# A change to a kernel

A Trainium2 kernel in raw Bass. Each change is traced through the code before it is run; then its result is given, and at the end why.

## The inputs

From the reference program:

~~~python
kernel_name = 'mk_gps_d1_gnn_r8_85d112'
~~~

The reference program's inputs, by name, type and shape:

~~~text
x: float32 [1250, 1024]
src: int32 [40000]
dst: int32 [40000]
L0_gnn_rms_w: float32 [1024]
L0_gnn_W_down: float32 [1024, 256]
L0_gnn_Wl: float32 [256, 256]
L0_gnn_Wr: float32 [256, 256]
L0_gnn_att: float32 [4, 64]
L0_gnn_W_up: float32 [256, 1024]
L0_mix_Wq: float32 [1024, 1024]
L0_mix_bq: float32 [1024]
L0_mix_Wk: float32 [1024, 1024]
L0_mix_bk: float32 [1024]
L0_mix_Wv: float32 [1024, 1024]
L0_mix_bv: float32 [1024]
L0_mix_Wo: float32 [1024, 1024]
L0_mix_bo: float32 [1024]
L0_ffn_gate_w: float32 [512, 1024]
L0_ffn_up_w: float32 [512, 1024]
L0_ffn_down_w: float32 [1024, 512]
L0_ffn_s_in: float32 [1]
L0_ffn_s_in_down: float32 [1]
~~~

## The kernel

This version passes the check below. Parts that the changes do not touch are left out, as marked.

~~~python
from contextlib import ExitStack
import concourse.bass as bass
from concourse import mybir
ALU = mybir.AluOpType
ACT = mybir.ActivationFunctionType
AX = mybir.AxisListType
F32 = mybir.dt.float32
I32 = mybir.dt.int32
BF16 = mybir.dt.bfloat16
F32R = mybir.dt.float32r
ds = bass.ds
N, D = 1250, 1024
E = 40000
HID, HEADS = 256, 4
DH = HID // HEADS
FF = 512
P = 128
KC = D // P
C = 125
NC = N // C
TE = 128
# ... lines 22 to 28 left out
PANELS = D // P
TILES = [(0, 417), (417, 417), (834, 416)]
SLOTS = 5
PERJ = 10
NJ = (NG - 1) // PERJ
# ... lines 34 to 38 left out
assert NC * C == N and NJ * PERJ + 1 == NG and NPAIR <= PB * P
# ... lines 40 to 53 left out
def allocate(nc, ctx):
# ... lines 55 to 57 left out
    k.src_list = nc.dram_tensor("src_list", (ROWS, TE), I32, kind="Internal").ap()
    k.dst_list = nc.dram_tensor("dst_list", (ROWS, TE), I32, kind="Internal").ap()
    k.xl_rows = nc.dram_tensor("xl_rows", (N, XW), F32, kind="Internal").ap()
    k.local_rows = nc.dram_tensor("local_rows", (PB * P, TE), BF16, kind="Internal").ap()
    k.chunk_list = nc.dram_tensor("chunk_list", (PB, P), I32, kind="Internal").ap()
    k.xn_t = sb("xn_t", [P, KC, N])
    k.big = sb("big", [P, NC * D])
# ... lines 65 to 79 left out
    k.bias_qkv = sb("bias_qkv", [P, 3, KC])
    k.part_iota = sb("part_iota", [P, 1])
    k.x_all = k.big[0:C, 0:NC * D].rearrange("p (c f) -> p c f", c=NC)
    k.wo = k.xn_t[:, :, 0:D]
    k.w_tile = k.score[:, :, :].rearrange("p (a i) h -> p a (i h)", a=3)
    k.work = parts[:, PB * P * EXTW:PB * P * EXTW + 3 * 512].rearrange("p (a i) -> p a i", a=3)
    return k
def allocate_late(nc, ctx, k):
    def sb(name, shape, dt=F32):
        return ctx.enter_context(nc.sbuf_tensor(name, shape, dt))
    k.gate_q = sb("gate_q", [P, KC, FF], BF16)
    k.up_q = sb("up_q", [P, KC, FF], BF16)
    k.down_q = sb("down_q", [P, FF // P, D], BF16)
    k.w_scale = sb("w_scale", [P, 4, 3])
    k.gnn_t = sb("gnn_t", [P, 2, N])
def prepare(nc, a, k):
    xn_t, big, ident, ident_b, xr_parts, xl_keep = k.xn_t, k.big, k.ident, k.ident_b, k.xr_parts, k.xl_keep
    self_score, src_idx, dst_local, key_t, chunk_row, att_b = k.self_score, k.src_idx, k.dst_local, k.key_t, k.chunk_row, k.att_b
    kv, bias_qkv, part_iota, src_list, dst_list, xl_rows = k.kv, k.bias_qkv, k.part_iota, k.src_list, k.dst_list, k.xl_rows
    local_rows, chunk_list, x_all = k.local_rows, k.chunk_list, k.x_all
    with ExitStack() as ctx:
        def S(name, shape, dt=F32):
# ... lines 102 to 106 left out
        wd = S("wd", [P, KC, HID])
        wlr = S("wlr", [P, 2, 2 * HID])
        rms_col = S("rms_col", [P, KC])
# ... lines 110 to 183 left out
        with nc.Block() as block:
            @block.sync
            def _(sp):
# ... lines 187 to 193 left out
                sp.dma_start(att_raw[:, :], a["L0_gnn_att"].rearrange("(a h) d -> a (h d)", a=1).to_broadcast([P, HID])).then_inc(s_w, 16)
                for i, name in enumerate(("L0_mix_bq", "L0_mix_bk", "L0_mix_bv")):
                    sp.dma_start(bias_qkv[:, i, :], a[name].rearrange("(k p) -> p k", p=P), allow_slow_non_contiguous=True).then_inc(s_w, 16)
# ... lines 197 to 217 left out
            def _(pool):
# ... lines 219 to 235 left out
                for b in range(PB):
                    for rows, lst in ((rows_d, dst_list), (rows_s, src_list)):
                        nc.gpsimd.indirect_dma_start(
                            out=rows[:, b, :], out_offset=None, in_=lst,
# ... lines 240 to 245 left out
            def _(pe):
# ... lines 247 to 249 left out
                def transposes(c):
# ... lines 251 to 253 left out
                    for kk in range(KC):
                        t = pe.transpose(ps_t[:, c % 2, kk // 4, (kk % 4) * C:(kk % 4) * C + C],
                                         x_all[:, c, kk * P:(kk + 1) * P], ident[0:C, 0:C])
                    t.then_inc(s_tr, 1)
                transposes(0)
                for c in range(NC):
# ... lines 260 to 262 left out
                    if c == 0:
                        pe.wait_ge(s_wd, KC)
# ... lines 265 to 267 left out
                    for kk in range(KC):
                        t = pe.matmul(ps_d[0:C, 0:HID], xn_t[:, kk, C * c:C * c + C], wd[:, kk, :],
                                      start=(kk == 0), stop=(kk == KC - 1))
# ... lines 271 to 274 left out
                    for kk in range(2):
                        t = pe.transpose(ps_s[:, kk * C:(kk + 1) * C], xd[:, kk * P:(kk + 1) * P], ident[0:C, 0:C])
# ... lines 277 to 280 left out
                    for kk in range(2):
                        t = pe.matmul(ps_lr[0:C, :], xd_t[:, kk, :], wlr[:, kk, :], start=(kk == 0), stop=(kk == 1))
# ... lines 283 to 290 left out
            def _(act):
# ... lines 292 to 294 left out
                for c in range(NC):
                    act.wait_ge(s_tr, c + 1)
                    for h in range(2):
                        t = act.activation(xn_t[:, 4 * h:4 * h + 4, C * c:C * c + C],
                                           ps_t[:, c % 2, h, 0:4 * C].rearrange("p (k n) -> p k n", k=4), ACT.Copy)
# ... lines 300 to 305 left out
                    act.activation(xd[:, :], ps_d[0:C, 0:HID], ACT.Copy, scale=rn[:, c:c + 1]).then_inc(s_xd, 1)
# ... lines 307 to 309 left out
                    act.activation(xd_t[:, :, :], ps_s[:, 0:2 * C].rearrange("p (k n) -> p k n", k=2), ACT.Copy).then_inc(s_xdts, 1)
# ... lines 311 to 314 left out
                    act.activation(xl_keep[:, c, 0:HID], ps_lr[0:C, 0:HID], ACT.Copy)
                    act.activation(xr[:, c % 2, :], ps_lr[0:C, HID:], ACT.Copy).then_inc(s_xlr, 1)
                    act.wait_ge(s_xlr, c + 1)
                    act.activation(xr_parts[:, c, 0, :], xr[:, c % 2, :], ACT.Copy).then_inc(s_hi, 1)
            @block.vector
            def _(v):
# ... lines 321 to 330 left out
                for kk in range(KC):
                    v.tensor_scalar(wd[:, kk, :], wd[:, kk, :], rms_col[:, kk:kk + 1], None, ALU.mult).then_inc(s_wd, 1)
# ... lines 333 to 407 left out
def score(nc, a, k):
    chunk_row, xr_parts, src_idx, xl_rows, local_rows = k.chunk_row, k.xr_parts, k.src_idx, k.xl_rows, k.local_rows
    xn_t, kv, bias_qkv, att_b, ident = k.xn_t, k.kv, k.bias_qkv, k.att_b, k.ident
# ... lines 411 to 416 left out
    BATCH = [(0, 4), (4, 4), (8, 2)]
    with ExitStack() as ctx:
# ... lines 419 to 424 left out
        idx_now = sb("idx_now", [P, 2, SLOTS * GP], I32)
        gath = sb("gath", [P, SLOTS, GP, XW])
# ... lines 427 to 430 left out
        wk = sb("wk", [P, KC, P])
        wv = sb("wv", [P, KC, P])
        k_exp = sb("k_exp", [P, 417])
        k_relu = sb("k_relu", [P, 417])
        k_t = sb("k_t", [P, N])
        v_t = sb("v_t", [P, N])
        k_rows = sb("k_rows", [C, NC, P])
        v_rows = sb("v_rows", [C, NC, P])
        w_tile = sb("w_tile", [P, 3, 512])
        ps_x = ps("ps_x", [P, 2, 2, 512])
        ps_m = ps("ps_m", [P, 2, 512])
        ps_t = ps("ps_t", [P, 512])
        s_gath = [sem(f"s_gath{i}") for i in range(SLOTS)]
# ... lines 444 to 451 left out
        s_mix = sem("s_mix")
        s_mfree = sem("s_mfree")
        s_ke = sem("s_ke")
        s_phi = sem("s_phi")
# ... lines 456 to 458 left out
        s_wt = sem("s_wt")
# ... lines 460 to 464 left out
        with nc.Block() as block:
            @block.sync
            def _(sp):
                def local(g, s, j):
                    sp.wait_ge(s_mt, g + 1)
                    sp.dma_start(local_bc[:, s % 2, :], local_flat[:, ds(g * (GP * TE), GP * TE)].to_broadcast([C, GP * TE])
                                 ).then_inc(s_loc[s % 2], 16)
                with sp.Fori(0, NJ) as j:
                    for s in range(PERJ):
                        local(j * PERJ + s, s, j)
                        if s == 0:
                            sp.wait_ge(s_mix, 6 * j + 3)
                            sp.dma_start(wk[:, :, :], wk_dram[:, :, ds(j * P, P)]).then_inc(s_wk, 16)
                        if s == 3:
                            sp.wait_ge(s_mix, 6 * j + 6)
                            sp.dma_start(wv[:, :, :], wv_dram[:, :, ds(j * P, P)]).then_inc(s_wv, 16)
                        if s == 5:
                            sp.wait_ge(s_wm, j + 1)
                            for i in range(3):
                                sp.dma_start(w_tile[:, i, :], w_rows[i][ds(j * P, P), :]).then_inc(s_wt, 16)
# ... lines 485 to 487 left out
            def _(pool):
                nc.gpsimd.memset(v_t[:, :], 0.0).then_inc(s_init, 1)
                nc.gpsimd.memset(k_rows[:, :, :], 0.0).then_inc(s_init, 1)
                def indices(j, half):
                    nc.gpsimd.tensor_copy(idx_now[:, half, :], src_idx[:, ds((2 * j + half) * (SLOTS * GP), SLOTS * GP)]
                                          ).then_inc(s_idx, 1)
                def gather(g, s, j):
# ... lines 495 to 500 left out
                    if s in (0, 5):
                        pool.wait_ge(s_idx, 2 * j + s // SLOTS + 1)
                        pool.nop().then_inc(s_tick, 1)
                    for q in range(GP):
                        nc.gpsimd.indirect_dma_start(
                            out=gath[:, s % SLOTS, q, :], out_offset=None, in_=xl_rows,
                            in_offset=bass.IndirectOffsetOnAxis(
                                ap=idx_now[:, s // SLOTS, (s % SLOTS) * GP + q:(s % SLOTS) * GP + q + 1], axis=0)
                        ).then_inc(s_gath[s % SLOTS], 16)
                indices(0, 0)
                with pool.Fori(0, NJ) as j:
                    for s in range(PERJ):
                        gather(j * PERJ + s, s, j)
                gather(NG - 1, 0, NJ)
            @block.tensor
            def _(pe):
                pe.sem_inc(s_xr, 2)
                pe.sem_inc(s_mix, 6)
                pe.sem_inc(s_t, 1)
                def chunk_of(g, q):
                    return pe.value_load(chunk_row[0:1, ds(g * GP + q, 1)], min_val=0, max_val=NC - 1)
                def target_rows(g, u, cs):
                    pe.wait_ge(s_mt, g + 3)
                    pe.wait_ge(s_z, g + 1)
                    for q in range(GP):
                        for part in range(2):
                            m = pe.matmul(ps_x[:, u, q // 2, (q % 2) * HID:(q % 2 + 1) * HID],
                                          mask_t[:, u, q * TE:(q + 1) * TE],
                                          xr_flat[:, ds(cs[q] * (2 * HID) + part * HID, HID)],
                                          start=(part == 0), stop=(part == 1))
                    m.then_inc(s_xr, 1)
                def panel_slice(j, w, s, first_use, g):
                    cs = []
                    for m in range(MS * s, min(MS * s + MS, 3 * KC)):
                        tile, kk = m // KC, m % KC
                        use = first_use + tile
                        lo, width = TILES[tile]
                        if kk == 0:
                            pe.wait_ge(s_mfree, 6 * j + use + 1)
                        mm = pe.matmul(ps_m[:, use % 2, 0:width], w[:, kk, :], xn_t[:, kk, lo:lo + width],
                                       start=(kk == 0), stop=(kk == KC - 1))
                        if kk == KC - 1:
                            mm.then_inc(s_mix, 1)
# ... lines 544 to 546 left out
                def rows_of(j, i, src, batch):
                    lo, count = BATCH[batch]
                    pe.wait_ge(s_tfree, 7 * j + i + 1)
                    for c in range(count):
                        t = pe.transpose(ps_t[0:C, c * P:(c + 1) * P], src[:, (lo + c) * C:(lo + c + 1) * C], ident[:, :])
# ... lines 552 to 558 left out
                with pe.Fori(0, NJ) as j:
                    cs = [chunk_of(j * PERJ, q) for q in range(GP)]
                    for s in range(PERJ):
                        target_rows(j * PERJ + s, s % 2, cs)
# ... lines 563 to 572 left out
                        if s == 6:
                            pe.wait_ge(s_phi, 3 * j + 4)
                        if 6 <= s <= 8:
                            rows_of(j, s - 2, k_t, s - 6)
                        if s < 5:
                            cs = panel_slice(j, wk, s, 0, j * PERJ + s + 1)
                        else:
                            cs = panel_slice(j, wv, s - 5, 3, j * PERJ + s + 1)
# ... lines 581 to 586 left out
            def _(act):
                act.sem_inc(s_mfree, 2)
# ... lines 589 to 594 left out
                def k_tile(j, tile):
                    width = TILES[tile][1]
                    act.wait_ge(s_mix, 6 * j + 7 + tile)
                    act.wait_ge(s_phi, 3 * j + tile + 1)
                    act.nop().then_inc(s_tick, 1)
                    act.activation(k_exp[:, 0:width], ps_m[:, tile % 2, 0:width], ACT.Exp, bias=bias_qkv[:, 1, ds(j, 1)])
                    act.activation(k_relu[:, 0:width], ps_m[:, tile % 2, 0:width], ACT.Relu,
                                   bias=bias_qkv[:, 1, ds(j, 1)]).then_inc(s_ke, 1)
                    act.wait_ge(s_ke, 3 * j + tile + 1)
                    act.sem_inc(s_mfree, 1)
                def v_tile(j, tile):
                    lo, width = TILES[tile]
                    act.wait_ge(s_mix, 6 * j + 10 + tile)
                    act.nop().then_inc(s_tick, 1)
                    act.activation(v_t[:, lo:lo + width], ps_m[:, (3 + tile) % 2, 0:width], ACT.Identity,
                                   bias=bias_qkv[:, 2, ds(j, 1)]).then_inc(s_vt, 1)
                    act.wait_ge(s_vt, 3 * j + tile + 2)
                    act.sem_inc(s_mfree, 1)
                def rows_copy(j, i, dst, batch):
                    lo, count = BATCH[batch]
                    act.wait_ge(s_t, 7 * j + i + 2)
                    act.activation(dst[:, lo:lo + count, :], ps_t[0:C, 0:count * P].rearrange("p (c f) -> p c f", c=count),
                                   ACT.Copy).then_inc(s_tfree, 1)
                def kv_copy(j):
                    act.wait_ge(s_t, 7 * j + 5)
                    act.nop().then_inc(s_tick, 1)
                    act.activation(kv[0:64, ds(j, 1), 0:64], ps_t[0:64, 0:64].unsqueeze(1), ACT.Copy)
                    act.activation(kv[64:P, ds(j, 1), 64:P], ps_t[64:P, 64:P].unsqueeze(1), ACT.Copy).then_inc(s_tfree, 1)
                with act.Fori(0, NJ) as j:
                    for s in range(PERJ):
                        absolute(j * PERJ + s, s % 2)
# ... lines 626 to 631 left out
                        if s in (1, 3, 4):
                            k_tile(j, (1, 3, 4).index(s))
                        if s in (6, 8, 9):
                            v_tile(j, (6, 8, 9).index(s))
# ... lines 636 to 640 left out
            def _(v):
# ... lines 642 to 644 left out
                v.sem_inc(s_phi, 1)
# ... lines 646 to 652 left out
                def add(g, s, j):
# ... lines 654 to 656 left out
                    v.wait_ge(s_gath[s % SLOTS], 64 * (2 * j + s // SLOTS + 1))
                    v.tensor_tensor(zb[:, u, :].rearrange("p (q d) -> p q d", q=GP), gath[:, s % SLOTS, :, 0:HID],
                                    ps_x[:, u, :, :].rearrange("p h (q d) -> p (h q) d", q=2), ALU.add).then_inc(s_z, 1)
                def reduce(g, s):
                    z = zb[:, s % 2, :].rearrange("p (q d) -> p q d", q=GP)
                    v.wait_ge(s_abs, g + 1)
                    own.do(v.tensor_tensor(z, z, att_b[:, :].unsqueeze(1).to_broadcast([P, GP, HID]), ALU.mult))
                    own.do(v.tensor_reduce(e16[:, :], zb[:, s % 2, :].rearrange("p (a d) -> p a d", d=DH), AX.X, ALU.add))
                    v.tensor_tensor(k.score[:, ds(g * GP, GP), :], e16[:, :].rearrange("p (q h) -> p q h", q=GP),
                                    gath[:, s % SLOTS, :, HID:XW], ALU.add).then_inc(s_sc, 1)
                def phi(j, tile):
                    lo, width = TILES[tile]
                    v.wait_ge(s_ke, 3 * j + tile + 1)
                    if tile == 0:
                        v.wait_ge(s_t, 7 * j + 1)
                    v.scalar_tensor_tensor(out=k_t[:, lo:lo + width], in0=k_exp[:, 0:width], scalar=1.0,
                                           in1=k_relu[:, 0:width], op0=ALU.min, op1=ALU.add).then_inc(s_phi, 1)
# ... lines 674 to 676 left out
                with v.Fori(0, NJ) as j:
                    own.base, own.n = j * (2 * PERJ), 0
                    for s in range(PERJ):
                        g = j * PERJ + s
                        add(g + 1, s + 1, j)
                        mask(g + 2, s + 2, j)
                        if s in (2, 4, 5):
                            phi(j, (2, 4, 5).index(s))
                        if s == 8:
                            v.wait_ge(s_wt, 48 * j + 48)
                            v.tensor_reduce(k.w_max[:, ds(j, 1), :].rearrange("p a b -> p (a b)"), w_tile[:, :, :], AX.X, ALU.max,
                                            apply_absolute_value=True).then_inc(s_wm, 1)
                        reduce(g, s)
                    assert own.n == 2 * PERJ
                own.base, own.n = NJ * 2 * PERJ, 0
                reduce(NG - 1, 0)
                v.wait_ge(s_sc, NG + 5)
def maxima(nc, a, k):
    key = k.key_t
    with ExitStack() as ctx:
# ... lines 697 to 710 left out
        rows = sb("rows", [HEADS, 4, PB * P])
# ... lines 712 to 731 left out
        with nc.Block() as block:
# ... lines 733 to 736 left out
            def _(pe):
# ... lines 738 to 754 left out
                for b in range(PB):
                    for h in range(HEADS):
                        lo = (b * HEADS + h) * TE
                        pe.transpose(ps_a[:, b, h * TE:(h + 1) * TE], top[:, lo:lo + TE], k.ident[:, :])
# ... lines 759 to 761 left out
            def _(act):
                act.wait_ge(s_tr, 1)
                act.activation(flat(peak_t[:, :, :]), flat(ps_a[:, :, :]), ACT.Copy).then_inc(s_cp, 1)
                act.wait_ge(s_tr, 2)
                act.activation(rows[:, :, :], ps_r[0:HEADS, :, 0:PB * P], ACT.Copy).then_inc(s_cp, 1)
                act.wait_ge(s_tr, 3)
                act.activation(back[:, :, :, :].rearrange("p a b c -> p (a b c)"), ps_l[:, 0:3 * PB * HEADS], ACT.Copy).then_inc(s_cp, 1)
                act.wait_ge(s_tr, 4)
                act.activation(last[:, :], ps_r[:, 0, 0:PB * P], ACT.Copy).then_inc(s_cp, 1)
                act.wait_ge(s_diff, 1)
                act.activation(k.sums[:, :, 0:HEADS], diff[:, :, :], ACT.Exp).then_inc(s_exp, 1)
                act.wait_ge(s_exp, 1)
            @block.vector
            def _(v):
                q = Steps(v, s_v)
                q.do(v.tensor_tensor(same[:, :, :], key[:, :, 1:], key[:, :, 0:TE - 1], ALU.is_equal))
                spread = same[:, :, :].unsqueeze(2).to_broadcast([P, PB, HEADS, TE - 1])
                for b in range(PB):
                    s3 = same[:, b, :].unsqueeze(1).to_broadcast([P, HEADS, TE - 1])
# ... lines 781 to 785 left out
                for i, end in ((0, 0), (1, TE - 1)):
                    q.mark(v.tensor_tensor(edge_pen[:, i, :, :], key[:, :, :], key[:, :, end:end + 1].to_broadcast([P, PB, TE]),
                                           ALU.is_equal))
                    q.mark(v.tensor_copy(ends[:, :, 2 + i, :], key[:, :, end:end + 1].to_broadcast([P, PB, HEADS])))
# ... lines 790 to 805 left out
                trail, lead, first_key, last_key = (rows[:, i, :] for i in range(4))
# ... lines 807 to 835 left out
                for b in range(PB):
                    m = ps_a[:, b, :].rearrange("p (h i) -> p i h", h=HEADS)
                    pairs = slice(b * P, (b + 1) * P)
                    q.mark(v.tensor_tensor(diff[:, pairs, :], k.score[:, pairs, :], m, ALU.subtract))
                    q.mark(v.tensor_tensor(k.sums[:, pairs, HEADS:2 * HEADS], m,
                                           last[:, pairs].unsqueeze(2).to_broadcast([P, P, HEADS]), ALU.mult))
                q.wait()
                v.sem_inc(s_diff, 1)
                q.do(v.tensor_copy(k.sums[:, :, 2 * HEADS], last[:, :]))
# ... lines 845 to 858 stand in the diff
        q.do(v.tensor_scalar(p2.bitcast(I32), t.bitcast(I32), EXPM, None, ALU.bitwise_and))
        q.do(v.tensor_scalar(p2, p2, 2.0 ** -6, 1.5 * 2.0 ** 20, ALU.max, ALU.mult))
        q.do(v.tensor_tensor(sc8, t, p2, ALU.add))
        q.do(v.tensor_tensor(sc8, sc8, p2, ALU.subtract))
# ... lines 863 to 868 stand in the diff
        q.do(v.tensor_scalar(b, b, 1.0, 1.5 * 2.0 ** 22, ALU.max, ALU.mult))
        q.do(v.tensor_tensor(a, a, b, ALU.add))
        q.do(v.tensor_tensor(a, a, b, ALU.subtract))
        q.do(v.tensor_tensor(blocks(out), blocks(a), wide(sc8), ALU.mult))
    STEPS = 17
def aggregate(nc, a, k, s_late):
    w_rows = weight_rows(a)
    wq_dram = a["L0_mix_Wq"].rearrange("(k p) o -> p k o", p=P)
# ... lines 877 to 882 stand in the diff
        def ps(name, shape):
            return ctx.enter_context(nc.psum_tensor("agg_" + name, shape, F32))
        def sem(name):
            return ctx.enter_context(nc.semaphore("agg_" + name))
        idx_now = sb("idx_now", [P, 2, SLOTS * GP], I32)
        gath = sb("gath", [P, SLOTS, GP, XW])
        hot = sb("hot", [P, 2, GP, C])
        node_iota = sb("node_iota", [P, C])
        wq = sb("wq", [P, KC, P])
        q_exp = sb("q_exp", [P, 417])
        q_relu = sb("q_relu", [P, 417])
        q_t = sb("q_t", [P, N])
        kv_now = sb("kv_now", [P, P])
        xq = sb("xq", [P, 3, 512], BF16)
        amax = sb("amax", [P, 32])
        small = sb("small", [P, 4, 32])
        zeros = sb("zeros", [1, 512], BF16)
        node = sb("node", [C, 4, NC, HEADS])
        gnn = k.work[0:C, 0, :].rearrange("p (u f) -> p u f", u=2)
        own_part = k.work[0:C, 1, :].rearrange("p (u f) -> p u f", u=2)
        ps_o = ps("ps_o", [P, 6, 512])
        ps_m = ps("ps_m", [P, 2, 512])
        o_flat = ps_o[:, :, :].rearrange("p a b -> p (a b)")
        EXTRA = 5 * 512
        s_gath = [sem(f"s_gath{i}") for i in range(SLOTS)]
# ... lines 908 to 913 left out
        s_mix = sem("s_mix")
        s_mfree = sem("s_mfree")
        s_qe = sem("s_qe")
        s_phi = sem("s_phi")
        s_kvn = sem("s_kvn")
        s_wt = sem("s_wt")
# ... lines 920 to 924 left out
        s_den = sem("s_den")
        s_pself = sem("s_pself")
        s_own = sem("s_own")
        s_gnn = sem("s_gnn")
        s_gt = sem("s_gt")
        s_gtc = sem("s_gtc")
        with nc.Block() as block:
# ... lines 932 to 938 stand in the diff
                        sp.dma_start(k.w_tile[:, i, :], w_rows[i][ds(j * P, P), :]).then_inc(s_wt, 16)
                sp.wait_ge(s_mix, 8 * NJ + 8)
                sp.dma_start(k.wo[:, :, :], a["L0_mix_Wo"].rearrange("(k p) o -> p k o", p=P)).then_inc(s_late, 16)
            @block.gpsimd
            def _(pool):
                nc.gpsimd.iota(node_iota[:, :], pattern=[[1, C]], base=0, channel_multiplier=0,
                               allow_small_or_imprecise_dtypes=True).then_inc(s_const, 1)
                nc.gpsimd.memset(zeros[:, :], 0.0).then_inc(s_const, 1)
                pool.wait_ge(s_wm, 1)
                nc.gpsimd.partition_all_reduce(k.w_scale[:, 0, :], k.w_scale[:, 1, :], P,
                                               bass.bass_isa.ReduceOp.max).then_inc(s_all, 1)
                def indices(j, half):
                    nc.gpsimd.tensor_copy(idx_now[:, half, :], k.src_idx[:, ds((2 * j + half) * (SLOTS * GP), SLOTS * GP)]
                                          ).then_inc(s_idx, 1)
                def gather(g, s, j):
# ... lines 954 to 959 left out
                    if s in (0, 5):
                        pool.wait_ge(s_idx, 2 * j + s // SLOTS + 1)
                        pool.nop().then_inc(s_tick, 1)
                    for q in range(GP):
                        nc.gpsimd.indirect_dma_start(
                            out=gath[:, s % SLOTS, q, :], out_offset=None, in_=k.xl_rows,
                            in_offset=bass.IndirectOffsetOnAxis(
                                ap=idx_now[:, s // SLOTS, (s % SLOTS) * GP + q:(s % SLOTS) * GP + q + 1], axis=0)
                        ).then_inc(s_gath[s % SLOTS], 16)
                indices(0, 0)
                with pool.Fori(0, NJ) as j:
                    for s in range(PERJ):
                        gather(j * PERJ + s, s, j)
                gather(NG - 1, 0, NJ)
                pool.wait_ge(s_own, 1)
                for c in range(NC):
                    if c >= 2:
                        pool.wait_ge(s_gnn, c - 1)
                    nc.gpsimd.tensor_tensor(own_part[:, c % 2, :].rearrange("p (h d) -> p h d", h=HEADS),
                                            k.xl_keep[:, c, 0:HID].rearrange("p (h d) -> p h d", h=HEADS),
                                            node[:, 3, c, :].unsqueeze(2).to_broadcast([C, HEADS, DH]), ALU.mult
                                            ).then_inc(s_own, 1)
            @block.tensor
            def _(pe):
                pe.sem_inc(s_agg, SLOTS)
                pe.sem_inc(s_mix, 8)
# ... lines 986 to 988 left out
                def aggregate_group(g, u, slot):
                    cs = [pe.value_load(k.chunk_row[0:1, ds(g * GP + q, 1)], min_val=0, max_val=NC - 1) for q in range(GP)]
                    pe.wait_ge(s_ready, (GP + 1) * g + GP + 1)
                    for q in range(GP):
                        pe.matmul(o_flat[0:C, ds(cs[q] * HID, HID)], hot[:, u, q, :], gath[:, slot, q, 0:HID],
                                  start=False, stop=False, skip_group_check=True)
                        m = pe.matmul(o_flat[0:C, ds(cs[q] * 16 + EXTRA, EXTW)], hot[:, u, q, :],
# ... lines 996 to 1017 stand in the diff
                    bank = ps_m[:, use % 2, :].bitcast(BF16).rearrange("p (b f) -> p b f", f=P)
                    for n, i in enumerate(tiles):
                        for c in range(4):
                            t = pe.transpose(bank[:, 4 * n + c, :], xq[:, i, c * P:(c + 1) * P], k.ident_b[:, :])
                    t.then_inc(s_mix, 1)
                with pe.Fori(0, NJ) as j:
# ... lines 1024 to 1040 stand in the diff
                pe.wait_ge(s_mfree, 8 * NJ + 2)
                for c in range(NC):
                    pe.wait_ge(s_gnn, c + 1)
                    if c >= 2:
                        pe.wait_ge(s_gtc, c - 1)
                    for h in range(2):
                        t = pe.transpose(ps_m[:, c % 2, h * C:(h + 1) * C], gnn[:, c % 2, h * P:(h + 1) * P], ident[0:C, 0:C])
                    t.then_inc(s_gt, 1)
            @block.scalar
            def _(act):
# ... lines 1051 to 1075 stand in the diff
                                t = act.activation(
                                    view[:, :, b, ds(j * 64, 64)],
                                    bank[:, n * 512:(n + 1) * 512].rearrange("p (q i b) -> p q b i", q=4, b=2)[:, :, b, :],
                                    ACT.Copy)
                        t.then_inc(s_mfree, 1)
                    else:
# ... lines 1082 to 1096 stand in the diff
                    act.wait_ge(s_gt, c + 1)
                    act.activation(k.gnn_t[:, :, c * C:(c + 1) * C], ps_m[:, c % 2, 0:2 * C].rearrange("p (h n) -> p h n", h=2),
                                   ACT.Copy).then_inc(s_gtc, 1)
                act.wait_ge(s_gtc, NC)
            @block.vector
            def _(v):
                v.sem_inc(s_phi, 1)
                v.sem_inc(s_xq, 3)
                own = Steps(v, s_v)
                own.do(v.tensor_reduce(k.w_scale[:, 1, :], k.w_max[:, :, :].rearrange("p j i -> p i j"), AX.X, ALU.max))
                v.sem_inc(s_wm, 1)
                v.wait_ge(s_all, 1)
                own.do(v.reciprocal(k.w_scale[:, 3, :], k.w_scale[:, 0, :]))
                own.do(v.tensor_scalar(k.w_scale[:, 1, :], k.w_scale[:, 3, :], 2688.0, None, ALU.mult))
                own.do(v.tensor_scalar(k.w_scale[:, 2, :], k.w_scale[:, 1, :], 1.0 + 2.0 ** -22, None, ALU.mult))
                own.do(v.reciprocal(k.w_scale[:, 3, :], k.w_scale[:, 1, :]))
                v.wait_ge(s_const, 2)
                quant = Quantiser(v, own, amax, small, [k.work[:, i, :] for i in range(2)])
                def weigh(g, s, j):
                    slot, u = s % SLOTS, s % 2
                    v.wait_ge(s_gath[slot], 64 * (2 * j + s // SLOTS + 1))
                    rows = gath[:, slot, :, 0:HID].rearrange("p q (h d) -> p q h d", h=HEADS)
                    v.tensor_tensor(rows, rows, k.sums[:, ds(g * GP, GP), 0:HEADS].unsqueeze(3).to_broadcast([P, GP, HEADS, DH]),
                                    ALU.mult).then_inc(s_ready, 1)
                    v.wait_ge(s_agg, g + 4)
                    for q in range(GP):
                        v.tensor_scalar(hot[:, u, q, :], node_iota[:, :], k.dst_local[:, ds(g * GP + q, 1)], None,
                                        ALU.is_equal).then_inc(s_ready, 1)
                def phi(j, tile):
# ... lines 1126 to 1132 stand in the diff
                with v.Fori(0, NJ) as j:
# ... lines 1134 to 1147 stand in the diff
                weigh(NG - 1, 0, NJ)
                v.wait_ge(s_psx, 1)
                extra = o_flat[0:C, EXTRA:EXTRA + 16 * NC].rearrange("p (c w) -> p c w", w=16)
                es = k.self_score[:, :, :]
                own.do(v.tensor_scalar(node[:, 0, :, 0:1], extra[:, :, 8:9], BIG, BIG, ALU.mult, ALU.subtract))
                own.do(v.tensor_tensor(node[:, 2, :, :], extra[:, :, 4:8], node[:, 0, :, 0:1].to_broadcast([C, NC, HEADS]), ALU.add))
                own.do(v.tensor_tensor(node[:, 1, :, :], node[:, 2, :, :], es, ALU.max))
                own.mark(v.tensor_tensor(node[:, 2, :, :], node[:, 2, :, :], node[:, 1, :, :], ALU.subtract))
# ... lines 1156 to 1165 left out
                for c in range(NC):
# ... lines 1167 to 1170 left out
                    own.do(v.tensor_tensor(out, o_flat[0:C, c * HID:(c + 1) * HID].rearrange("p (h d) -> p h d", h=HEADS),
                                           node[:, 0, c, :].unsqueeze(2).to_broadcast([C, HEADS, DH]), ALU.mult))
                    v.wait_ge(s_own, c + 2)
                    v.tensor_tensor(gnn[:, u, :], gnn[:, u, :], own_part[:, u, :], ALU.add).then_inc(s_gnn, 1)
def finish(nc, a, k, out, s_late):
    attn_t, gnn_t, ident_b = k.big, k.gnn_t, k.ident_b
    with ExitStack() as ctx:
# ... lines 1178 to 1183 left out
        w_up = k.parts[:, 0:2 * D].rearrange("p (k o) -> p k o", k=2)
        bo = k.parts[0:C, 2 * D:3 * D]
        x_in = k.xl_keep[:, :, :].rearrange("p c f -> p (c f)")[:, 0:2 * D].rearrange("p (u f) -> p u f", u=2)
        h = k.kv[0:C, 0:D // P, :].rearrange("p a b -> p (a b)")
        work = [k.score[:, :, :].rearrange("p i h -> p (i h)"), k.parts[:, 3 * D:4 * D]]
        x_bo = sb("x_bo", [C, 2, D])
        x1 = sb("x1", [C, 3, D])
        amax = sb("amax", [C, D // 16])
        small = sb("small", [C, 4, D // 16])
        xq = sb("xq", [C, D], BF16)
        xq_t = sb("xq_t", [P, KC, C], BF16)
        e = sb("e", [C, FF])
        hid = sb("hid", [C, FF])
        hq = sb("hq", [C, FF], BF16)
        hq_t = sb("hq_t", [P, FF // P, C], BF16)
        y = sb("y", [C, 2, D])
# ... lines 1200 to 1202 left out
        fs = sb("fs", [P, 8])
        ps_y = ps("ps_y", [P, 2, 512])
        ps_g = ps("ps_g", [P, 2, 512])
        ps_tx = ps("ps_tx", [P, KC, P], BF16)
# ... lines 1207 to 1229 left out
        with nc.Block() as block:
            @block.sync
            def _(sp):
# ... lines 1233 to 1235 left out
                sp.dma_start(bo[:, :], a["L0_mix_bo"].rearrange("(a f) -> a f", a=1).to_broadcast([C, D])).then_inc(s_w, 16)
                sp.dma_start(w_up[:, :, :], a["L0_gnn_W_up"].rearrange("(k p) o -> p k o", p=P)).then_inc(s_w, 16)
                for i, name in enumerate(("L0_ffn_s_in", "L0_ffn_s_in_down")):
                    sp.dma_start(fs[:, i:i + 1], a[name].rearrange("(a f) -> a f", a=1).to_broadcast([P, 1])).then_inc(s_w, 16)
# ... lines 1240 to 1266 left out
            def _(pe):
                pe.wait_ge(s_late, 16)
                pe.wait_ge(s_w, 64)
                for c in range(NC + 2):
                    if c < NC:
# ... lines 1272 to 1274 left out
                        for half in range(2):
                            cols = slice(half * 512, half * 512 + 512)
                            for kk in range(KC):
                                pe.matmul(ps_y[0:C, half, :], attn_t[:, kk * N + C * c:kk * N + C * c + C], k.wo[:, kk, cols],
                                          start=(kk == 0), stop=False)
                            for kk in range(2):
                                m = pe.matmul(ps_y[0:C, half, :], gnn_t[:, kk, nodes], w_up[:, kk, cols],
                                              start=False, stop=(kk == 1))
                        m.then_inc(s_y, 1)
                    if 1 <= c <= NC:
# ... lines 1285 to 1288 left out
                        for kk in range(KC):
                            t = pe.transpose(ps_tx[:, kk, 0:C], xq[:, kk * P:(kk + 1) * P], ident_b[0:C, 0:C])
# ... lines 1291 to 1294 left out
                        for i, w in enumerate((k.gate_q, k.up_q)):
                            for kk in range(KC):
                                m = pe.matmul(ps_g[0:C, i, :], xq_t[:, kk, :], w[:, kk, :], start=(kk == 0), stop=(kk == KC - 1))
                        m.then_inc(s_g, 1)
                    if c >= 2:
# ... lines 1300 to 1303 left out
                        for kk in range(FF // P):
                            t = pe.transpose(ps_th[:, kk, 0:C], hq[:, kk * P:(kk + 1) * P], ident_b[0:C, 0:C])
# ... lines 1306 to 1309 left out
                        for half in range(2):
                            for kk in range(FF // P):
                                m = pe.matmul(ps_dn[0:C, half, :], hq_t[:, kk, :], k.down_q[:, kk, half * 512:half * 512 + 512],
                                              start=(kk == 0), stop=(kk == FF // P - 1))
                        m.then_inc(s_dn, 1)
            @block.scalar
            def _(act):
                for c in range(NC + 2):
# ... lines 1318 to 1320 left out
                    if 1 <= c <= NC:
# ... lines 1322 to 1325 left out
                        act.activation(xq_t[:, :, :], ps_tx[:, :, 0:C], ACT.Copy).then_inc(s_xqt, 1)
# ... lines 1327 to 1329 left out
                        act.activation(e[:, :], ps_g[0:C, 0, :], ACT.Silu, scale=fs[0:C, 5:6]).then_inc(s_e, 1)
                    if c >= 2:
# ... lines 1332 to 1335 left out
                        act.activation(hq_t[:, :, :], ps_th[:, 0:FF // P, 0:C], ACT.Copy).then_inc(s_hqt, 1)
# ... lines 1337 to 1339 left out
                        act.activation(y[:, b % 2, :], ps_dn[0:C, :, :].rearrange("p a b -> p (a b)"), ACT.Copy,
                                       scale=fs[0:C, 7:8]).then_inc(s_t, 1)
            @block.vector
            def _(v):
                own = Steps(v, s_v)
                v.wait_ge(s_w, 64)
                own.do(v.tensor_scalar(fs[:, 2:4], fs[:, 0:2], 1.0 + 2.0 ** -22, None, ALU.mult))
                own.do(v.reciprocal(root[:, 6:8], fs[0:C, 0:2]))
                own.mark(v.tensor_scalar(fs[0:C, 5:7], k.w_scale[0:C, 3, 0:2], root[:, 6:7], None, ALU.mult))
                own.do(v.tensor_scalar(fs[0:C, 7:8], k.w_scale[0:C, 3, 2:3], root[:, 7:8], None, ALU.mult))
                quant = Quantiser(v, own, amax, small, work)
                for c in range(NC + 1):
                    if c < NC:
# ... lines 1353 to 1365 left out
                        v.sem_inc(s_sq, 1)
                        v.wait_ge(s_root, c + 1)
                        own.do(v.reciprocal(root[:, 2:3], root[:, 1:2]))
                        own.do(v.tensor_tensor(root[:, 3:4], root[:, 2:3], root[:, 2:3], ALU.mult))
                        own.do(v.tensor_tensor(root[:, 4:5], root[:, 3:4], root[:, 0:1], ALU.mult))
                        own.do(v.tensor_scalar(root[:, 5:6], root[:, 4:5], -0.5, 1.5, ALU.mult, ALU.add))
                        own.do(v.tensor_tensor(root[:, 6:7], root[:, 2:3], root[:, 5:6], ALU.mult))
# ... lines 1373 to 1379 stand in the diff
                        v.wait_ge(s_e, b + 1)
                        own.do(v.scalar_tensor_tensor(out=hid[:, :], in0=ps_g[0:C, 1, :], scalar=fs[0:C, 6:7], in1=e[:, :],
                                                      op0=ALU.mult, op1=ALU.mult))
# ... lines 1383 to 1389 stand in the diff
        k = allocate(nc, top)
        s_late = top.enter_context(nc.semaphore("s_late"))
        prepare(nc, a, k)
        score(nc, a, k)
        maxima(nc, a, k)
        allocate_late(nc, top, k)
        aggregate(nc, a, k, s_late)
        finish(nc, a, k, out, s_late)
def kernel(**inputs):
    import numpy as np
    import concourse.bacc as bacc
    from concourse.bass_utils import run_bass_kernel_spmd as run
# ... lines 1402 to 1407 left out
    out = nc.dram_tensor("out_0", (N, D), F32, kind="ExternalOutput").ap()
    build(nc, a, out)
    result = run(nc, [arrays], core_ids=[0])
    return result.results[0]["out_0"]
~~~

## The check

Each version is built for the chip and then run in the instruction-level simulator with its race detector on. The run must end, and the outputs must be finite and agree with the reference within bounds. A version can fail by a data race, a semaphore race, a deadlock, NaN or inf, wrong values, a read of memory that it has not written, or a refusal by the build. The simulator fills memory that was never written with NaN and refuses most reads of bytes that still belong to an earlier tile.

## Change 1, to the kernel above

~~~diff
--- before.py
+++ after.py
@@ -845,14 +845,12 @@
 class Quantiser:
     def __init__(self, v, steps, amax, small, work):
         self.v, self.q, self.amax, self.small, self.work = v, steps, amax, small, work
-    def run(self, x, out, rows, width, scale, scale_up):
+    def scales(self, x, rows, width, scale, scale_up):
         v, q = self.v, self.q
         nb = width // 16
         amax = self.amax[0:rows, 0:nb]
         t, p2, sc8, inv = (self.small[0:rows, i, 0:nb] for i in range(4))
-        a, b = (self.work[i][0:rows, 0:width] for i in range(2))
         blocks = lambda ap: ap.rearrange("p (n s) -> p n s", s=16)
-        wide = lambda ap: ap.unsqueeze(2).to_broadcast([rows, nb, 16])
         q.do(v.tensor_reduce(amax, blocks(x), AX.X, ALU.max, apply_absolute_value=True))
         q.do(v.tensor_scalar(t, amax, 1.0 / 6.0, scale, ALU.mult, ALU.mult))
         q.do(v.tensor_scalar(t, t, 448.0, None, ALU.min))
@@ -863,6 +861,13 @@
         q.do(v.tensor_scalar(t, sc8, 2.0 ** -20, None, ALU.max))
         q.do(v.reciprocal(inv, t))
         q.do(v.tensor_scalar(inv, inv, scale_up, None, ALU.mult))
+    def values(self, x, out, rows, width):
+        v, q = self.v, self.q
+        nb = width // 16
+        sc8, inv = (self.small[0:rows, i, 0:nb] for i in (2, 3))
+        a, b = (self.work[i][0:rows, 0:width] for i in range(2))
+        blocks = lambda ap: ap.rearrange("p (n s) -> p n s", s=16)
+        wide = lambda ap: ap.unsqueeze(2).to_broadcast([rows, nb, 16])
         q.do(v.tensor_tensor(blocks(a), blocks(x), wide(inv), ALU.mult))
         q.do(v.tensor_scalar(a, a, 6.0, -6.0, ALU.min, ALU.max))
         q.do(v.tensor_scalar(b.bitcast(I32), a.bitcast(I32), EXPM, None, ALU.bitwise_and))
@@ -877,6 +882,7 @@
     xn_t, attn_t, ident = k.xn_t, k.big, k.ident
     sums_flat = k.sums.rearrange("p i w -> p (i w)")
     MS = 3
+    Q_USE, A_USE, W_USE = (0, 1, 3), (2, 4, 6), (5, 7)
     with ExitStack() as ctx:
         def sb(name, shape, dt=F32):
             return ctx.enter_context(nc.sbuf_tensor("agg_" + name, shape, dt))
@@ -932,7 +938,7 @@
             @block.sync
             def _(sp):
                 with sp.Fori(0, NJ) as j:
-                    sp.wait_ge(s_mix, 8 * j + 3)
+                    sp.wait_ge(s_mix, 8 * j + 4)
                     sp.dma_start(wq[:, :, :], wq_dram[:, :, ds(j * P, P)]).then_inc(s_wq, 16)
                     sp.wait_ge(s_xq, 3 * j + 3)
                     for i in range(3):
@@ -996,22 +1002,25 @@
                                       sums_flat[:, ds((g * GP + q) * EXTW, EXTW)],
                                       start=False, stop=False, skip_group_check=True)
                     m.then_inc(s_agg, 1)
+                def attention(j, tile):
+                    lo, width = TILES[tile]
+                    pe.wait_ge(s_mfree, 8 * j + A_USE[tile] + 1)
+                    pe.wait_ge(s_phi, 3 * j + tile + 2)
+                    pe.matmul(ps_m[:, A_USE[tile] % 2, 0:width], kv_now[:, :], q_t[:, lo:lo + width],
+                              start=True, stop=True).then_inc(s_mix, 1)
                 def panel_slice(j, s):
                     for m in range(MS * s, min(MS * s + MS, 3 * KC)):
                         tile, kk = m // KC, m % KC
                         lo, width = TILES[tile]
+                        use = Q_USE[tile]
+                        if m == 2 * KC:
+                            attention(j, 0)
                         if kk == 0:
-                            pe.wait_ge(s_mfree, 8 * j + tile + 1)
-                        mm = pe.matmul(ps_m[:, tile % 2, 0:width], wq[:, kk, :], xn_t[:, kk, lo:lo + width],
+                            pe.wait_ge(s_mfree, 8 * j + use + 1)
+                        mm = pe.matmul(ps_m[:, use % 2, 0:width], wq[:, kk, :], xn_t[:, kk, lo:lo + width],
                                        start=(kk == 0), stop=(kk == KC - 1))
                         if kk == KC - 1:
                             mm.then_inc(s_mix, 1)
-                def attention(j, tile):
-                    lo, width = TILES[tile]
-                    pe.wait_ge(s_mfree, 8 * j + 3 + tile + 1)
-                    pe.wait_ge(s_phi, 3 * j + tile + 2)
-                    pe.matmul(ps_m[:, (3 + tile) % 2, 0:width], kv_now[:, :], q_t[:, lo:lo + width],
-                              start=True, stop=True).then_inc(s_mix, 1)
                 def weights_t(j, use, tiles):
                     pe.wait_ge(s_mfree, 8 * j + use + 1)
                     pe.wait_ge(s_xq, 3 * j + 3 + tiles[-1] + 1)
@@ -1024,17 +1033,16 @@
                     for s in range(PERJ):
                         if s == 0:
                             pe.wait_ge(s_wq, 16 * j + 16)
+                            pe.wait_ge(s_kvn, j + 1)
                         if s < 8:
                             panel_slice(j, s)
+                        aggregate_group(j * PERJ + s, s % 2, s % SLOTS)
                         if s == 8:
-                            pe.wait_ge(s_kvn, j + 1)
-                            attention(j, 0)
                             attention(j, 1)
+                            weights_t(j, W_USE[0], (0, 1))
                         if s == 9:
                             attention(j, 2)
-                            weights_t(j, 6, (0, 1))
-                            weights_t(j, 7, (2,))
-                        aggregate_group(j * PERJ + s, s % 2, s % SLOTS)
+                            weights_t(j, W_USE[1], (2,))
                 aggregate_group(NG - 1, 0, 0)
                 pe.matmul(ps_o[0:C, 5, 256:257], zeros[:, 0:C], zeros[:, 0:1], start=False, stop=True,
                           skip_group_check=True).then_inc(s_psx, 1)
@@ -1051,25 +1059,27 @@
                 act.sem_inc(s_mfree, 2)
                 def q_tile(j, tile):
                     width = TILES[tile][1]
-                    act.wait_ge(s_mix, 8 * j + 9 + tile)
+                    use = Q_USE[tile]
+                    act.wait_ge(s_mix, 8 * j + 9 + use)
                     act.wait_ge(s_phi, 3 * j + tile + 1)
                     act.nop().then_inc(s_tick, 1)
-                    act.activation(q_exp[:, 0:width], ps_m[:, tile % 2, 0:width], ACT.Exp, bias=k.bias_qkv[:, 0, ds(j, 1)])
-                    act.activation(q_relu[:, 0:width], ps_m[:, tile % 2, 0:width], ACT.Relu,
+                    act.activation(q_exp[:, 0:width], ps_m[:, use % 2, 0:width], ACT.Exp, bias=k.bias_qkv[:, 0, ds(j, 1)])
+                    act.activation(q_relu[:, 0:width], ps_m[:, use % 2, 0:width], ACT.Relu,
                                    bias=k.bias_qkv[:, 0, ds(j, 1)]).then_inc(s_qe, 1)
                     act.wait_ge(s_qe, 3 * j + tile + 1)
                     act.sem_inc(s_mfree, 1)
                 def attention_copy(j, tile):
                     lo, width = TILES[tile]
-                    act.wait_ge(s_mix, 8 * j + 12 + tile)
+                    use = A_USE[tile]
+                    act.wait_ge(s_mix, 8 * j + 9 + use)
                     act.nop().then_inc(s_tick, 1)
-                    act.activation(attn_t[:, ds(j * N + lo, width)], ps_m[:, (3 + tile) % 2, 0:width], ACT.Copy
+                    act.activation(attn_t[:, ds(j * N + lo, width)], ps_m[:, use % 2, 0:width], ACT.Copy
                                    ).then_inc(s_mfree, 1)
                 def weights_copy(j, use):
                     act.wait_ge(s_mix, 8 * j + 9 + use)
                     act.nop().then_inc(s_tick, 1)
                     bank = ps_m[:, use % 2, :].bitcast(BF16)
-                    if use == 6:
+                    if use == W_USE[0]:
                         for n, dst in enumerate((k.gate_q, k.up_q)):
                             view = dst[:, :, :].rearrange("p (b q) i -> p q b i", b=2)
                             for b in range(2):
@@ -1082,15 +1092,17 @@
                         act.activation(k.down_q[:, :, ds(j * P, P)], bank[:, 0:512].rearrange("p (q o) -> p q o", q=4),
                                        ACT.Copy).then_inc(s_mfree, 1)
                 with act.Fori(0, NJ) as j:
-                    act.wait_ge(s_mix, 8 * j + 6)
+                    act.wait_ge(s_mix, 8 * j + 7)
                     act.nop().then_inc(s_tick, 1)
                     act.activation(kv_now[:, :].unsqueeze(1), k.kv[:, ds(j + 1, 1), :], ACT.Copy).then_inc(s_kvn, 1)
-                    for tile in range(3):
-                        q_tile(j, tile)
-                    for tile in range(3):
-                        attention_copy(j, tile)
-                    weights_copy(j, 6)
-                    weights_copy(j, 7)
+                    q_tile(j, 0)
+                    q_tile(j, 1)
+                    attention_copy(j, 0)
+                    q_tile(j, 2)
+                    attention_copy(j, 1)
+                    weights_copy(j, W_USE[0])
+                    attention_copy(j, 2)
+                    weights_copy(j, W_USE[1])
                 act.wait_ge(s_den, 1)
                 act.activation(node[:, 2:4, :, :], node[:, 2:4, :, :], ACT.Exp).then_inc(s_pself, 1)
                 for c in range(NC):
@@ -1126,7 +1138,7 @@
                     lo, width = TILES[tile]
                     v.wait_ge(s_qe, 3 * j + tile + 1)
                     if tile == 0:
-                        v.wait_ge(s_mix, 8 * j + 6)
+                        v.wait_ge(s_mix, 8 * j + 7)
                     v.scalar_tensor_tensor(out=q_t[:, lo:lo + width], in0=q_exp[:, 0:width], scalar=1.0,
                                            in1=q_relu[:, 0:width], op0=ALU.min, op1=ALU.add).then_inc(s_phi, 1)
                 start = own.n
@@ -1134,14 +1146,18 @@
                     own.base, own.n = j * (3 * Quantiser.STEPS) + start, 0
                     for s in range(PERJ):
                         weigh(j * PERJ + s, s, j)
-                        if s in (3, 6, 8):
-                            phi(j, (3, 6, 8).index(s))
+                        if s in (2, 6, 8):
+                            phi(j, (2, 6, 8).index(s))
+                        if s in (0, 3, 5):
+                            i = (0, 3, 5).index(s)
+                            if i == 0:
+                                v.wait_ge(s_wt, 48 * j + 48)
+                            quant.scales(k.w_tile[:, i, :], P, 512, k.w_scale[:, 1, i:i + 1], k.w_scale[:, 2, i:i + 1])
                         if s in (1, 4, 7):
                             i = (1, 4, 7).index(s)
                             if i == 0:
-                                v.wait_ge(s_wt, 48 * j + 48)
                                 v.wait_ge(s_mix, 8 * j + 8)
-                            quant.run(k.w_tile[:, i, :], xq[:, i, :], P, 512, k.w_scale[:, 1, i:i + 1], k.w_scale[:, 2, i:i + 1])
+                            quant.values(k.w_tile[:, i, :], xq[:, i, :], P, 512)
                             v.sem_inc(s_xq, 1)
                     assert own.n == 3 * Quantiser.STEPS
                 own.base, own.n = NJ * 3 * Quantiser.STEPS + start, 0
@@ -1373,7 +1389,8 @@
                         own.do(v.tensor_scalar(h, xc, mv[:, 0:1], root[:, 6:7], ALU.subtract, ALU.mult))
                         if c:
                             v.wait_ge(s_tx, c)
-                        quant.run(h, xq[:, :], C, D, fs[0:C, 0:1], fs[0:C, 2:3])
+                        quant.scales(h, C, D, fs[0:C, 0:1], fs[0:C, 2:3])
+                        quant.values(h, xq[:, :], C, D)
                         v.sem_inc(s_xq, 1)
                     if c >= 1:
                         b = c - 1
@@ -1383,7 +1400,8 @@
                         v.sem_inc(s_hid, 1)
                         if b:
                             v.wait_ge(s_th, b)
-                        quant.run(hid[:, :], hq[:, :], C, FF, fs[0:C, 1:2], fs[0:C, 3:4])
+                        quant.scales(hid[:, :], C, FF, fs[0:C, 1:2], fs[0:C, 3:4])
+                        quant.values(hid[:, :], hq[:, :], C, FF)
                         v.sem_inc(s_hq, 1)
 def build(nc, a, out):
     with ExitStack() as top:
~~~

### Trace

1. The hunks in order.
- `Quantiser.run` splits into `scales` (amax, t, p2, sc8, inv) and `values` (a, b, out).
- The tuples `Q_USE`, `A_USE`, `W_USE` renumber the eight uses of `ps_m` per trip.
- The SP wait before loading `wq` becomes `8 * j + 4`.
- `attention` moves above `panel_slice` and is called inside it at m == 16; banks follow `use % 2`.
- On PE, the `s_kvn` wait moves to s == 0, `aggregate_group` precedes the attention and weight work, and W0 moves to s == 8.
- On ACT, `q_tile`, `attention_copy` and `weights_copy` take new numbers and a new order; the kv_now wait becomes `8 * j + 7`.
- On Vector, the `phi` wait becomes `8 * j + 7`, phi runs at 2, 6, 8, scales at 0, 3, 5, values at 1, 4, 7.
- `finish` calls both halves back to back.

2. Does the split lose a name or a step? `scales` holds reduce, two for t, two for p2, two for sc8, then t, reciprocal and inv: 10 steps. `values` holds mult, clamp, and, b, a add, a subtract and final mult: 7. The sum is 17, equal to `STEPS = 17`, so `assert own.n == 3 * Quantiser.STEPS` holds at 51. `values` takes sc8 and inv from `small` indices 2 and 3, the same slots that `scales` unpacks. It uses neither t nor p2. `a`, `b`, `wide` and `blocks` are all redefined there.

3. Can `small` be overwritten between the halves? The Vector order is scales0 (s=0), values0 (1), scales1 (3), values1 (4), scales2 (5), values2 (7). Only `weigh` and `phi` run between halves, and they write gath, hot and q_t. In `finish` the halves are adjacent. Each half goes through `own.do`; the body of `Steps` is left out, but its count and base arithmetic are unchanged. The pairs stay intact.

4. PE's order of `s_mix` increments must match the use numbers. With KC = 8 and MS = 3, Q0 ends at m=7 in slice 2 (use 0). Q1 ends at m=15 in slice 5 (use 1). At m=16 of that same slice `attention(j, 0)` is issued (use 2), before tile 2's kk == 0 matmul. Q2 ends at m=23 in slice 7 (use 3). At s=8 come A1 (4) and W0 (5); at s=9 come A2 (6) and W1 (7). The order is 0 to 7, with one increment each. From the initial 8, use u of trip j completes at 8j+9+u, the value that every ACT function now waits for.

5. Banks and `s_mfree`. Use u waits for 8j+u+1; two are pre-credited, so u-1 uses of the trip must be free, that is 0 to u-2. Use u-2 has the same parity and is the previous owner of the bank. ACT frees in the order Q0, Q1, A0, Q2, A1, W0, A2, W1, which is 0 to 7. Could Q2's sequencer `sem_inc` overtake the increment attached to A0's copy? `act.wait_ge(s_qe, 3 * j + tile + 1)` stands before it, and Q2's Relu follows the A0 copy in ACT's strict FIFO. Nor can Q1's credit come late, since its `sem_inc` precedes the A0 copy in program order. For trip 1, use 0 needs 9, which is 2 plus seven frees, A2 included: bank 0's last owner is gone. The final `8 * NJ + 2` is the complete total.

6. Moved hazard waits against trip j-1.
- `wq`: its last reader is Q2, complete at 8(j-1)+12 = 8j+4, the new SP value.
- `kv_now` and `q_t`: the last reader is A2 (use 6), complete at 8(j-1)+15 = 8j+7, the new value on both ACT and Vector.
- `xq`: values0 waits for 8j+8, the completion of W1. scales0 does not write xq, so it may run ahead of that wait.
- `w_tile`: SP reloads after `s_xq` reaches 3j+3, when values2 of the previous trip has been issued through `own.do`; both halves' reads precede that. scales0 now owns the wait `48 * j + 48`, and values0 follows it.
- At j=0 the thresholds 4, 7, 7 and 8 are covered by the initial 8.

7. Does attention read finished q_t and kv_now? A0 waits for `s_phi` 3j+2, reached by phi0 from the initial 1; A1 waits for 3j+3 and A2 for 3j+4. `s_kvn` at s=0 precedes them all. phi1 writes only columns 417 to 833 while A0 reads 0 to 416. `q_exp` is reused for Q1 only after phi0, by ACT's `s_phi` wait of 3j+2.

8. Is there a circular wait within a trip? Group g's `weigh` needs `s_agg` at g+4, meaning group g-2 complete.
- Vector s=2: phi0 needs Q0 from PE slice 2. PE reaches it after group 1, whose weigh is done. No dependence on group 2.
- PE slice 5: A0 needs phi0, which Vector issues at s=2 after a weigh needing only group 0. Q2's first matmul needs Q1 free; ACT needs phi0 and Q1's matmul, both available.
- Vector s=6: weigh needs group 4, before slice 5 on PE; phi1 needs Q1's activation, from m=15. Group 5 on PE needs only weigh 5.
- Vector s=8: weigh needs group 6. phi2 needs Q2 from slice 7, before group 7, and ACT must have passed A0's copy, whose matmul is in slice 5.
- PE s=8: group 8 needs weigh 8, ahead of phi2; A1 needs phi1 and A0 free; W0 needs Q2 free and `s_xq` 3j+5, given at Vector s=4.
- PE s=9: group 9 needs weigh 9, which needs group 7. A2 needs phi2 and A1 free; W1 needs W0 free and `s_xq` 3j+6, given at s=7.
No arrow goes backward.

9. Trip edge. Vector s=0 of trip j+1 needs group 8 for weigh and then w_tile data. SP's two conditions, Q2 complete and values2 complete, both lie in trip j's earlier part. Vector s=1 waits for W1; PE reaches it after group 9, and ACT needs nothing from Vector beyond phi2. PE's early `s_kvn` wait needs ACT to finish W1's copy and see A2, both already issued by PE in trip j. On the last trip, `aggregate_group(NG - 1, 0, 0)` follows A2 and W1 and waits only for the last weigh.

10. PSUM groups: A0 starts and stops in bank 0 after Q1's stop in bank 1 and before Q2's start in bank 1, so no open ps_m group loses its has_written bits. `ps_o` occupies other banks. W0's eight bf16 blocks of 128 fill exactly 2048 bytes of one bank, as the PSUM page of the Trainium skill sizes it, and unit-step 128-wide transposes land in place. The ACT branch `use == W_USE[0]` matches 5; the other branch serves 7. The attention_copy destination and widths are unchanged. The pool gather's waits (lines 954-959) are left out; the number and order of `s_agg` increments they could see are unchanged.

11. Weighing: no fault was found. The riskiest new access is A0 writing bank 0 in the middle of the panel and reading q_t early; `pe.wait_ge(s_mfree, 8 * j + A_USE[tile] + 1)` and `pe.wait_ge(s_phi, 3 * j + tile + 2)` close it. The forecast is a run that ends with the same values.

Verdict before the run: it passes the check (chance of passing: 93 in 100).

### Result

The version passed the check.

## Why change 1 passed

A near version failed with a data race:

~~~text
PsumBankConflict: PSUM bank conflict (core 0): Activation READ(agg_ps_m) and the earlier PE WRITE(agg_ps_m) both use PSUM bank 7, partitions 0-31, and nothing orders them: the earlier instruction is PE instruction #1610 and engine Activation is only synchronized with PE instructions through #1609.
Prior Instruction I-4675 :  PE Matmult out=[dt.float32@agg_ps_m_set+512:[[1024, 128], [1, 417]]] in=[dt.float32@xn_t_set+9167:[[10000, 128], [1, 417]], dt.float32@agg_wq_set+896:[[1024, 128], [1, 128]]] start_tensor_calc=False stop_tensor_calc=True tile_size=(128, 128) tile_position=(0, 0)  update:S[agg_s_mix]++1
[cut]
~~~

From that version to this one:

~~~diff
--- before.py
+++ after.py
@@ -1003,4 +1003,10 @@
                                       start=False, stop=False, skip_group_check=True)
                     m.then_inc(s_agg, 1)
+                def attention(j, tile):
+                    lo, width = TILES[tile]
+                    pe.wait_ge(s_mfree, 8 * j + A_USE[tile] + 1)
+                    pe.wait_ge(s_phi, 3 * j + tile + 2)
+                    pe.matmul(ps_m[:, A_USE[tile] % 2, 0:width], kv_now[:, :], q_t[:, lo:lo + width],
+                              start=True, stop=True).then_inc(s_mix, 1)
                 def panel_slice(j, s):
                     for m in range(MS * s, min(MS * s + MS, 3 * KC)):
@@ -1008,4 +1014,6 @@
                         lo, width = TILES[tile]
                         use = Q_USE[tile]
+                        if m == 2 * KC:
+                            attention(j, 0)
                         if kk == 0:
                             pe.wait_ge(s_mfree, 8 * j + use + 1)
@@ -1014,10 +1022,4 @@
                         if kk == KC - 1:
                             mm.then_inc(s_mix, 1)
-                def attention(j, tile):
-                    lo, width = TILES[tile]
-                    pe.wait_ge(s_mfree, 8 * j + A_USE[tile] + 1)
-                    pe.wait_ge(s_phi, 3 * j + tile + 2)
-                    pe.matmul(ps_m[:, A_USE[tile] % 2, 0:width], kv_now[:, :], q_t[:, lo:lo + width],
-                              start=True, stop=True).then_inc(s_mix, 1)
                 def weights_t(j, use, tiles):
                     pe.wait_ge(s_mfree, 8 * j + use + 1)
@@ -1033,6 +1035,4 @@
                             pe.wait_ge(s_wq, 16 * j + 16)
                             pe.wait_ge(s_kvn, j + 1)
-                        if s == 5:
-                            attention(j, 0)
                         if s < 8:
                             panel_slice(j, s)
~~~

The fragile place is the numbering of `s_mix`. ACT never learns which matmul raised it, only the count, so PE must issue uses 0 to 7 in number order. Slice 5 covers m = 15, 16, 17: m = 15 is the last matmul of Q1 (use 1) and m = 16 the first of Q2 (use 3). The line `if m == 2 * KC:` with `attention(j, 0)` puts use 2 exactly between them.

The near version called `attention(j, 0)` under `if s == 5:`, before the slice. A0 then raised `s_mix` to 8j+10, the value `q_tile(j, 1)` waits for, while Q1 still lacked its kk = 7 matmul. The message names that matmul: the offset in `xn_t_set+9167` is 7·1250 + 417, `agg_wq_set+896` is 7·128, and it carries `stop_tensor_calc=True`. It writes `agg_ps_m` at +512, `ps_m` bank 1 (PSUM bank 7). ACT was ordered only through #1609, likely A0's matmul, and read beside #1610.

The deciding rule, from the code, is that a count must not be reached before the producer it stands for has completed. That two engines must not meet in one bank and quadrant is in the Trainium skill's PSUM page and in the message.

On a chip. No chip run of this version is shown, and a pass in the simulator leaves that open.

The trace in hindsight. The forecast was right. Step 4 decided it: Q1 ends at m = 15, A0 comes at m = 16 of the same slice, and use u completes at 8j+9+u. Step 5's bank credits and step 6's thresholds 8j+4, 8j+7 and 8j+8 recount correctly, as do the 10 + 7 operations of step 2. Steps 3 and 6 lean on the left-out body of `Steps`, and step 10 on the left-out gather waits; the pass agrees with both in the simulator only. Step 11 named A0's write to bank 0 as riskiest but credited the `s_mfree` and `s_phi` waits; the placement at `m == 2 * KC` matters as much.

To carry over. When uses of alternating PSUM banks share one counting semaphore and a use is moved, write out the producer's increments matmul by matmul within the slice and match each with the number its consumer waits for. A slice boundary need not be a tile boundary.
